# A change to a kernel

A Trainium2 kernel in raw Bass. Each change is traced through the code before it is run; then its result is given, and at the end why.

## The inputs

From the reference program:

~~~python
kernel_name = 'mk_decoder_postln_d1_seqx_r8_3322b9'
~~~

The reference program's inputs, by name, type and shape:

~~~text
x: float32 [8, 256, 128]
ctx_1024: float32 [8, 256, 128]
L0_attn_Wq: float32 [128, 128]
L0_attn_bq: float32 [128]
L0_attn_Wk: float32 [128, 128]
L0_attn_bk: float32 [128]
L0_attn_Wv: float32 [128, 128]
L0_attn_bv: float32 [128]
L0_attn_Wo: float32 [128, 128]
L0_attn_bo: float32 [128]
L0_xattn_Wq: float32 [128, 8]
L0_xattn_bq: float32 [8]
L0_xattn_Wout: float32 [128, 128]
L0_xattn_bout: float32 [128]
L0_ffn_Wg: float32 [8, 128]
L0_ffn_W1: float32 [8, 128, 512]
L0_ffn_W2: float32 [8, 256, 128]
~~~

## The kernel

This version passes the check below. Parts that the changes do not touch are left out, as marked.

~~~python
from contextlib import ExitStack
import concourse.bass as bass
from concourse import mybir
F32 = mybir.dt.float32
F32R = mybir.dt.float32r
F16 = mybir.dt.float16
I32 = mybir.dt.int32
U32 = mybir.dt.uint32
ALU = mybir.AluOpType
ACT = mybir.ActivationFunctionType
AX = mybir.AxisListType
P = 128
B, S, D = 8, 256, 128
N = B * S
NT = N // P
HEADS, DK = 16, 8
XC = 8
TOPK = 11
E, K2 = 8, 2
FF = 256
CAP = N * K2 * 5 // 4 // E
NBLK = CAP // P
GROUPS = [(0, 4), (4, 4), (8, 8)]
DENSE = 2
SPARSE = E - DENSE
LN_EPS = 1e-5
ATT_EPS = 1e-6
ROW = D + E + 2
FAR = 8192
LOW = -3.0e38
W_Q, W_K, W_BQ, W_BK, W_BO, W_XQ, W_V, W_C = 0, 128, 256, 257, 258, 259, 267, 395
W_O, W_OX, W_OR, W_XO, W_G, W_END = 403, 531, 539, 667, 795, 803
V_V, V_QB, V_O, V_XQ, V_XO, V_END = 0, 128, 136, 264, 272, 400
T_ID, T_HEAD, T_SCALE, T_EXP, T_SLOT, T_TOK, T_TRI, T_END = 0, 128, 272, 280, 288, 296, 312, 440
RSQRT_SEED = float(0x5F1FFFF9)
RSQRT_A, RSQRT_B = 0.703952253, 0.703952253 * 2.38924456
RSQRT_OPS = 9
VX = D + XC
ROUNDS = 13
NORM3_DVE = [1, 1, 2, 2]
NORM2_DVE = [2, 0, 3]
ROUND_CTX = [4, 5, 6, 7, 8, 8, 9, 9]
class Order:
    def __init__(self, eng, sem):
        self.eng, self.sem, self.n = eng, sem, 0
    def mark(self, ins):
        self.n += 1
        ins.then_inc(self.sem, 1)
        return self.n
    def wait(self, n):
        self.eng.wait_ge(self.sem, n)
    def done(self, ins):
        self.n += 1
        ins.then_inc(self.sem, 1)
        self.eng.wait_ge(self.sem, self.n)
def units():
    dense = [(e, 4 * g, 4) for g in range(NT // 4) for e in range(DENSE)]
    sparse = [(e, b0, n) for e in range(DENSE, E) for b0, n in ((0, 3), (3, 2))]
    return dense, sparse
def decoder_layer(nc, xt, xr, ctxt, weights, vectors, tables, dft, idft, w1, w2, out):
    ctx = ExitStack()
    with ctx:
        def sb(name, shape, dt=F32):
            return ctx.enter_context(nc.sbuf_tensor(name, shape, dt))
        def sem(name):
            return ctx.enter_context(nc.semaphore(name))
        slots_d = nc.dram_tensor("slots_d", [SPARSE * CAP, ROW], F32, kind="Internal").ap()
        sum_d = nc.dram_tensor("sum_d", [2 * N, D], F32, kind="Internal").ap()
# ... lines 69 to 71 left out
        W = sb("W", [P, W_END])
# ... lines 73 to 80 left out
        ident = tab[:, T_ID:T_ID + P]
        tri16 = sb("tri16", [P, P], F16)
        ones16 = sb("ones16", [P, P], F16)
        NH = 4
# ... lines 85 to 99 left out
        stats = sb("stats", [P, NT, 6])
        mv = sb("mv", [P, NT, 2])
        var = sb("var", [P, NT])
        half = sb("half", [P, NT], I32)
        rs = sb("rs", [P, NT])
        ra = sb("ra", [P, NT])
        nmr = sb("nmr", [P, NT])
# ... lines 107 to 131 left out
        H = NT // 2
        x2g = sb("x2g", [P, NT, ROW])
# ... lines 134 to 152 left out
        slot = sb("slot", [P, NT, 2], U32)
        xe = sb("xe", [P, SPARSE, NBLK, ROW])
        upper = sb("upper", [P, SPARSE, NBLK])
        idx = sb("idx", [P, SPARSE, NBLK], U32)
        xeTh = sb("xeTh", [P, 2, 3 * P], F32R)
        xeTl = sb("xeTl", [P, 2, 3 * P], F32R)
        gel = sb("gel", [P, 2, 4 * P])
        ye = [y[:, :, :].rearrange("p t d -> p (t d)")[:, 0:SPARSE // 2 * NBLK * D].rearrange(
            "p (s b d) -> p s b d", s=SPARSE // 2, b=NBLK) for y in (x, x1)]
        dacc = r
        lower = ctxT[:, :].rearrange("p (t d) -> p t d", d=D)
        higher = x2g[:, :, 0:D]
        res = xT[:, :].rearrange("p (t d) -> p t d", d=D)
        bank = [ctx.enter_context(nc.psum_tensor(f"bank{i}", [P, 512], F32)) for i in range(8)]
        pqk = bank[0][:, :].rearrange("p (a n) -> p a n", a=2)
        pv = bank[1][:, 0:2 * VX].rearrange("p (t n) -> p t n", t=2)
        pkT = bank[2][:, 0:S].rearrange("p (t n) -> p t n", t=2)
        pnum = bank[3][:, :].rearrange("p (t n) -> p t n", t=2)
        poT = bank[4][:, 0:S]
        py = bank[5][:, 0:2 * VX].rearrange("p (t n) -> p t n", t=2)
        pkk = bank[6][:, 0:D + HEADS]
        pkc = bank[7][:, 0:P].rearrange("p (t b c) -> p t b c", t=2, b=B)
        pqb, pcen, pwox = (bank[7][:, P + XC * i:P + XC * (i + 1)] for i in range(3))
        pkf = bank[0][:, P:2 * P].rearrange("p (a n) -> p a n", a=2)
        pqf = bank[1][:, 0:P].rearrange("p (a n) -> p a n", a=2)
        pcorr = bank[3][:, 0:S]
        prT = bank[4][:, 0:P].rearrange("p (h n) -> p h n", h=2)
        pO = [bank[6][:, :].rearrange("p (b n) -> p b n", b=4), bank[7][:, :].rearrange("p (b n) -> p b n", b=4)]
        plg = bank[2][:, 0:H * E].rearrange("p (t e) -> p t e", e=E)
        ppos = bank[2][:, P:P + H * E].rearrange("p (t e) -> p t e", e=E)
        pT = bank[5]
        pT2 = [bank[5], bank[1], bank[5], bank[5]]
        pH = [bank[0], bank[1], bank[3], bank[4]]
        pY = [bank[6][:, :].rearrange("p (t n) -> p t n", n=D), bank[7][:, :].rearrange("p (t n) -> p t n", n=D)]
        ld_w = sem("ld_w")
        ld_w2 = sem("ld_w2")
        ld_vec = sem("ld_vec")
        ld_tab = sem("ld_tab")
        ld_xT = [sem(f"ld_xT{i}") for i in range(4)]
        ld_x = sem("ld_x")
        ld_ctx = sem("ld_ctx")
        ld_dft = sem("ld_dft")
        ld_w1 = sem("ld_w1")
        ld_moe = sem("ld_moe")
        W1_high = sem("W1_high")
        W1_split = sem("W1_split")
        x2T_high = sem("x2T_high")
        x2T_split = sem("x2T_split")
        xeT_split = sem("xeT_split")
# ... lines 202 to 248 left out
        O_raw = sem("O_raw")
        norm2_ready = sem("norm2_ready")
        x2_dve = sem("x2_dve")
        x2_act = sem("x2_act")
        x2T_raw = sem("x2T_raw")
        x2T_copied = sem("x2T_copied")
# ... lines 255 to 264 left out
        idx_ready = sem("idx_ready")
        scattered = sem("scattered")
        ld_slots = [sem(f"ld_slots{e}") for e in range(SPARSE)]
        upper_ready = sem("upper_ready")
        placed_lower = sem("placed_lower")
        placed_upper = sem("placed_upper")
        xeT_raw = sem("xeT_raw")
        xeT_high = sem("xeT_high")
        h_raw = sem("h_raw")
        h_gelu = sem("h_gelu")
        h_ready = sem("h_ready")
        ye_raw = sem("ye_raw")
        ye_taken = sem("ye_taken")
        ld_lower = [sem(f"ld_lower{h}") for h in range(2)]
        ld_upper = [sem(f"ld_upper{g}") for g in range(4)]
        lower_summed = sem("lower_summed")
        summed_dve = sem("summed_dve")
        summed_pool = sem("summed_pool")
        norm3_ready = sem("norm3_ready")
        out_dve = sem("out_dve")
        out_act = sem("out_act")
        out_stored = sem("out_stored")
        dense, sparse = units()
        every = dense + sparse
        DLAG = 2
        def sparse_unit(u):
            return u - len(dense)
        block = ctx.enter_context(nc.Block())
        @block.sync
        def _(sp):
            sp.dma_start(xT[:, 0:512], xt[:, 0:512]).then_inc(ld_xT[0], 16)
            sp.dma_start(vec[:, :], vectors.partition_broadcast(P)).then_inc(ld_vec, 16)
            sp.dma_start(tab[:, :], tables).then_inc(ld_tab, 16)
            sp.dma_start(W[:, W_O:], weights[:, W_O:]).then_inc(ld_w2, 16)
            sp.dma_start(xT[:, 512:1024], xt[:, 512:1024]).then_inc(ld_xT[1], 16)
            sp.dma_start(x[:, :, :], xr.rearrange("(t p) d -> p t d", p=P)).then_inc(ld_x, 16)
            for i in range(2, 4):
                sp.dma_start(xT[:, 512 * i:512 * (i + 1)], xt[:, 512 * i:512 * (i + 1)]).then_inc(ld_xT[i], 16)
            sp.dma_start(ctxT[:, :], ctxt).then_inc(ld_ctx, 16)
            sp.dma_start(fwd[:, :, :], dft).then_inc(ld_dft, 16)
            sp.dma_start(inv[:, :, :], idft).then_inc(ld_dft, 16)
            sp.dma_start(W1[:, :, :], w1.rearrange("e d f -> d e f")).then_inc(ld_w1, 16)
            sp.dma_start(W2[:, :, :, :], w2.rearrange("e (c f) d -> f e c d", f=P)).then_inc(ld_moe, 16)
            sp.wait_ge(xe_set, 1)
            sp.dma_start(slots_d.rearrange("(p n) d -> p (n d)", p=P),
                         xe[:, :, :, :].rearrange("p s b d -> p (s b d)")).then_inc(slots_zeroed, 16)
            sp.dma_start(sum_d.rearrange("(p n) d -> p (n d)", p=P),
                         xe[:, :, :, :].rearrange("p s b d -> p (s b d)")[:, 0:2 * NT * D]).then_inc(sums_begun, 16)
            sp.wait_ge(scattered, 16 * 2 * NT)
            for s in range(SPARSE):
                sp.dma_start(xe[:, s, :, :], slots_d[CAP * s:CAP * (s + 1), :].rearrange("(b p) d -> p b d", p=P)
                             ).then_inc(ld_slots[s], 16)
            sp.wait_ge(placed_lower, 16 * NBLK * (SPARSE - 1))
            for h in range(2):
                sp.dma_start(lower[:, H * h:H * (h + 1), :],
                             sum_d[N // 2 * h:N // 2 * (h + 1), :].rearrange("(t p) d -> p t d", p=P)
                             ).then_inc(ld_lower[h], 16)
            sp.wait_ge(placed_upper, 16 * NBLK)
            for g in range(4):
                sp.dma_start(higher[:, 4 * g:4 * g + 4, :],
                             sum_d[N + 512 * g:N + 512 * (g + 1), :].rearrange("(t p) d -> p t d", p=P)
                             ).then_inc(ld_upper[g], 16)
            for g in range(4):
                sp.wait_ge(out_dve, g + 1)
                sp.wait_ge(out_act, g + 1)
                sp.dma_start(out[512 * g:512 * (g + 1), :].rearrange("(t p) d -> p t d", p=P),
                             res[:, 4 * g:4 * g + 4, :]).then_inc(out_stored, 16)
            sp.wait_ge(out_stored, 64)
        @block.tensor
        def _(pe):
            def keep_warm(n, into=bank[6]):
                for _ in range(n):
                    nc.tensor.matmul(into[:, :].rearrange("p (a n) -> p a n", a=4), ones16[:, :], ones16[:, :].unsqueeze(1).broadcast_to([P, 4, P]),
                                     start=True, stop=True)
            def project_qk(b):
                pe.wait_ge(ld_xT[b // 2], 16)
                if b >= 1:
                    pe.wait_ge(qk_parts, 4 * b)
                for a, w in ((0, W_Q), (1, W_K)):
                    last = nc.tensor.matmul(pqk[:, a, :], W[:, w:w + D], xT[:, S * b:S * (b + 1)], start=True, stop=True)
                last.then_inc(qk_raw, 1)
            def project_v(b):
                if b >= 1:
                    pe.wait_ge(v_biased, b)
                for t in range(2):
                    j = 2 * b + t
                    last = nc.tensor.matmul(pv[:, t, :], xT[:, P * j:P * (j + 1)], W[:, W_V:W_V + VX],
                                            start=True, stop=True)
                last.then_inc(v_raw, 1)
            def turn_k(b):
                pe.wait_ge(qk_phi, b + 1)
                if b == 0:
                    pe.wait_ge(ld_tab, 16)
                if b >= 1:
                    pe.wait_ge(kT_copied, b)
                for t in range(2):
                    last = nc.tensor.transpose(pkT[:, t, :], phi[:, b % 2, 1, P * t:P * (t + 1)], ident)
                last.then_inc(kT_raw, 1)
            def keys_values(b):
# ... lines 364 to 373 left out
            def attend(b):
                pe.wait_ge(kk_masked, b + 1)
                if b >= 1:
                    pe.wait_ge(o_ready, b)
                for t in range(2):
                    last = nc.tensor.matmul(pnum[:, t, 0:D + HEADS], phi[:, b % 2, 0, P * t:P * (t + 1)],
                                            kvm[:, b % 2, :], start=True, stop=True)
                last.then_inc(num_raw, 1)
            def turn_o(b):
                pe.wait_ge(o_ready, b + 1)
                if b >= 1:
                    pe.wait_ge(oT_copied, b)
                for t in range(2):
                    last = nc.tensor.transpose(poT[:, P * t:P * (t + 1)], o[:, b % 2, t, :], ident)
                last.then_inc(oT_raw, 1)
            def project_o(b):
                pe.wait_ge(oT_copied, b + 1)
                if b == 0:
                    pe.wait_ge(wox_copied, 1)
                if b >= 1:
                    pe.wait_ge(y_summed, b)
                for t in range(2):
                    last = nc.tensor.matmul(py[:, t, :], oT[:, b % 2, P * t:P * (t + 1)], W[:, W_O:W_O + VX],
                                            start=True, stop=True)
                last.then_inc(y_raw, 1)
            def project_ctx(b):
                if b == 0:
                    pe.wait_ge(ld_ctx, 16)
                    pe.wait_ge(wox_copied, 1)
                for t in range(2):
                    j = 2 * b + t
                    last = nc.tensor.matmul(pkc[:, t, b, :], ctxT[:, P * j:P * (j + 1)], W[:, W_XQ:W_XQ + XC],
                                            start=True, stop=True)
                last.then_inc(kc_raw, 1)
            def spectrum(into, of):
                for a in range(2):
                    for t in range(2):
                        last = nc.tensor.matmul(into[:, a, :], fwd[:, t, P * a:P * (a + 1)], of[:, t, :],
                                                start=(t == 0), stop=(t == 1))
                return last
            def centre():
                pe.wait_ge(one_set, 1)
                nc.tensor.matmul(pcen, negmean[:, 0:1].broadcast_to([P, P]), W[:, W_XQ:W_XQ + XC], start=True, stop=True
                                 ).then_inc(cen_raw, 1)
            def fold():
                pe.wait_ge(cen_ready, 1)
                nc.tensor.matmul(pqb, W[:, W_BO:W_BO + 1].broadcast_to([P, P]), W[:, W_C:W_C + XC], start=True, stop=True
                                 ).then_inc(fold_raw, 1)
            def bias_o(h):
                nc.tensor.matmul(pO[h], one[0:1, 0:1].broadcast_to([1, P]),
                                 vec[0:1, V_XO:V_XO + D].unsqueeze(1).broadcast_to([1, 4, D]), start=True, stop=False,
                                 skip_group_check=True)
            def fold_o():
                pe.wait_ge(ld_w2, 16)
                pe.wait_ge(fold_copied, 1)
                nc.tensor.matmul(pwox, W[:, W_OR:W_OR + D], W[:, W_C:W_C + XC], start=True, stop=True).then_inc(wox_raw, 1)
            pe.wait_ge(consts_set, 1)
            keep_warm(8)
# ... lines 432 to 470 left out
            pe.wait_ge(spec_ready, 2)
            nc.tensor.matmul(pcorr, s2[:, 0:1].broadcast_to([P, P]), inv[:, 1, :], start=False, stop=True).then_inc(corr_raw, 1)
            bias_o(0)
            bias_o(1)
# ... lines 475 to 489 left out
            def turn_x2(i, g):
                if NORM2_DVE[g]:
                    pe.wait_ge(x2_dve, sum(n > 0 for n in NORM2_DVE[:g + 1]))
                pe.wait_ge(x2_act, g + 1)
                if i >= 2:
                    pe.wait_ge(x2T_copied, i)
                for t in range(4):
                    last = nc.tensor.transpose(pT2[i][:, P * t:P * (t + 1)], x2g[:, 4 * i + t, 0:D], ident)
                last.then_inc(x2T_raw, 1)
            def logits(g):
                t0, n = GROUPS[g]
                pe.wait_ge(x2T_copied, (t0 + n) // 4)
                if g >= 1:
                    pe.wait_ge(pos_copied, g)
                for t in range(n):
                    j = t0 + t
                    last = nc.tensor.matmul(plg[:, t, :], x2T[:, P * j:P * (j + 1)], W[:, W_G:W_G + E],
                                            start=True, stop=True)
                last.then_inc(lg_raw, 1)
            def up(u):
# ... lines 510 to 519 left out
                for f, h in enumerate((0, 2, 1, 3)):
                    if u >= 1:
                        pe.wait_ge(h_gelu if h < 2 else h_ready, 2 * u - 1 + h % 2)
                    wh, wl = W1h[:, e, P * h:P * (h + 1)], W1l[:, e, P * h:P * (h + 1)]
                    nc.tensor.matmul(pH[h][:, 0:P * n], wh, xh, start=True, stop=False)
                    nc.tensor.matmul(pH[h][:, 0:P * n], wh, xl, start=False, stop=False)
                    nc.tensor.matmul(pH[h][:, 0:P * n], wl, xh, start=False, stop=True).then_inc(h_raw, 1)
            def down(u):
                e, t0, n = every[u]
                if u == 0:
                    pe.wait_ge(ld_moe, 16)
                pe.wait_ge(h_ready, 2 * (u + 1))
                if u >= 2:
                    pe.wait_ge(ye_taken, u - 1)
                if u < 2:
                    pe.wait_ge(o2_summed, 4 * (u + 1))
                for t in range(n):
                    for c in range(2):
                        last = nc.tensor.matmul(pY[u % 2][:, t, :], hT[:, u % NH, c, P * t:P * (t + 1)], W2[:, e, c, :],
                                                start=(c == 0), stop=(c == 1))
                last.then_inc(ye_raw, 1)
            def turn_xe(u):
                s = sparse_unit(u)
                e, b0, n = every[u]
                pe.wait_ge(ld_slots[e - DENSE], 16)
                if s >= 1:
                    pe.wait_ge(xeT_split, s)
                for t in range(n):
                    last = nc.tensor.transpose(pT[:, P * t:P * (t + 1)], xe[:, e - DENSE, b0 + t, 0:D], ident)
                last.then_inc(xeT_raw, 1)
            def places(g):
# ... lines 551 to 555 left out
                for i in range(t0):
                    nc.tensor.matmul(ppos[:, 0:n, :], ones16[:, :], m16[:, i:i + 1, :].broadcast_to([P, n, E]),
                                     start=(i == 0), stop=False, skip_group_check=True)
                nc.tensor.matmul(ppos[:, 0:n, :], tri16[:, :], m16[:, t0:t0 + n, :], start=(g == 0), stop=False,
                                 skip_group_check=True)
                for i in range(n - 1):
                    last = nc.tensor.matmul(ppos[:, i + 1:n, :], ones16[:, :],
                                            m16[:, t0 + i:t0 + i + 1, :].broadcast_to([P, n - 1 - i, E]),
                                            start=False, stop=(i == n - 2), skip_group_check=True)
                last.then_inc(pos_raw, 1)
            keep_warm(16, bank[0])
            turn_x2(0, 0)
            keep_warm(4, bank[0])
            logits(0)
            keep_warm(9, bank[0])
            turn_x2(1, 1)
            keep_warm(3, bank[0])
            places(0)
            for u in range(len(dense)):
                up(u)
                if u == 0:
# ... lines 577 to 583 left out
                if u >= DLAG:
                    down(u - DLAG)
                if u == 2:
                    places(2)
            n = len(dense)
            down(n - 2)
            turn_xe(n)
            down(n - 1)
            for u in range(n, len(every)):
                if u + 1 < len(every):
                    turn_xe(u + 1)
                up(u)
                if u > n:
                    down(u - 1)
            down(len(every) - 1)
        @block.scalar
        def _(act):
            def qk_part(b, a):
                act.wait_ge(qk_raw, b + 1)
                if b >= 2:
                    act.wait_ge(qk_phi, b - 1)
                bias = W[:, W_BQ + a:W_BQ + a + 1]
                nc.scalar.activation(qke[:, b % 2, a, :], pqk[:, a, :], ACT.Exp, bias=bias).then_inc(qk_parts, 1)
                nc.scalar.activation(qkr[:, b % 2, a, :], pqk[:, a, :], ACT.Relu, bias=bias).then_inc(qk_parts, 1)
            def copy_kT(b):
                act.wait_ge(kT_raw, b + 1)
                if b >= 2:
                    act.wait_ge(kk_raw, b - 1)
                nc.scalar.activation(kphi[:, b % 2, :, :], pkT, ACT.Copy).then_inc(kT_copied, 1)
            def copy_oT(b):
                act.wait_ge(oT_raw, b + 1)
                if b >= 2:
                    act.wait_ge(y_raw, b - 1)
                nc.scalar.activation(oT[:, b % 2, :], poT, ACT.Copy).then_inc(oT_copied, 1)
            nc.scalar.dma_start(W[:, 0:W_O], weights[:, 0:W_O]).then_inc(ld_w, 16)
            act.wait_ge(one_set, 1)
            nc.scalar.activation(warm[:, :], one[:, :], ACT.Exp)
            act.wait_ge(ld_w, 16)
            for i in range(ROUNDS):
                if i < B:
# ... lines 624 to 630 left out
                if 9 <= i <= 10:
                    if i == 9:
                        act.wait_ge(ld_w1, 16)
                    for e in range(4 * i - 36, 4 * i - 32):
                        nc.scalar.activation(W1h[:, e, :], W1[:, e, :], ACT.Copy).then_inc(W1_high, 1)
            def norm1(g):
                act.wait_ge(norm1_ready, 1)
                for t in range(4 * g, 4 * g + 4):
                    ins = nc.scalar.activation(x1[:, t, :], r[:, t, :], ACT.Identity, scale=rs[:, t:t + 1], bias=nmr[:, t:t + 1])
                    if t % 2:
                        ins.then_inc(x1_act, 1)
            def scale_k():
                act.wait_ge(kf_raw, 1)
                for to, a, c in ((k1[:, 0, :], 0, 0), (k1[:, 1, :], 1, 1), (k2[:, 0, :], 1, 2), (k2[:, 1, :], 0, 1),
                                 (va[:, 0, :], 0, 4), (va[:, 1, :], 1, 5), (vb[:, 0, :], 1, 5), (vb[:, 1, :], 0, 6)):
                    ins = nc.scalar.activation(to, pkf[:, a, :], ACT.Copy, scale=tab[:, T_SCALE + c:T_SCALE + c + 1])
                ins.then_inc(kf_scaled, 1)
            scale_k()
            for g in range(4):
                norm1(g)
            act.wait_ge(top_ready, 1)
            nc.scalar.activation(cexp[:, :], pcorr, ACT.Exp, bias=ntop[:, 0:1]).then_inc(c_exp, 1)
            def norm(to, tiles, count, n, done):
                act.wait_ge(count, n)
                for t in tiles:
                    last = nc.scalar.activation(to(t), r[:, t, :], ACT.Identity, scale=rs[:, t:t + 1], bias=nmr[:, t:t + 1])
                last.then_inc(done, 1)
            def copy_x2T(i):
                act.wait_ge(x2T_raw, i + 1)
                nc.scalar.activation(x2T[:, 512 * i:512 * (i + 1)], pT2[i][:, :], ACT.Copy).then_inc(x2T_copied, 1)
            def high_x2T(i):
                act.wait_ge(x2T_copied, i + 1)
                if i >= 2:
                    act.wait_ge(h_raw, 4 * DENSE * (i - 1))
                nc.scalar.activation(x2Th[:, i % 2, :], x2T[:, 512 * i:512 * (i + 1)], ACT.Copy).then_inc(x2T_high, 1)
            def norm2(g):
                t0, n = GROUPS[g]
                norm(lambda t: x2g[:, t, 0:D], range(t0 + NORM2_DVE[g], t0 + n), norm2_ready, g + 1, x2_act)
            def gates(g):
                act.wait_ge(diff_ready, g + 1)
                t0, n = GROUPS[g]
                nc.scalar.activation(th[:, t0:t0 + n], gd[:, t0:t0 + n], ACT.Tanh, scale=0.5).then_inc(gate_tanh, 1)
            def gelu(u):
                e, t0, n = every[u]
                for c in range(2):
                    act.wait_ge(h_raw, 4 * u + (1 if c == 0 else 3))
                    if u >= 1:
                        act.wait_ge(h_ready, 2 * u - 1 + c)
                    nc.scalar.activation(gel[:, c, 0:P * n], pH[c][:, 0:P * n], ACT.Gelu).then_inc(h_gelu, 1)
            def copy_xe(u):
                s = sparse_unit(u)
                e, b0, n = every[u]
                act.wait_ge(xeT_raw, s + 1)
                if s >= 2:
                    act.wait_ge(h_raw, 4 * (u - 1))
                nc.scalar.activation(xeTh[:, u % 2, 0:P * n], pT[:, 0:P * n], ACT.Copy).then_inc(xeT_high, 1)
            norm2(0)
# ... lines 688 to 697 left out
            copy_x2T(2)
            copy_x2T(3)
            high_x2T(2)
            gelu(2)
            gates(2)
            gelu(3)
            high_x2T(3)
            for u in range(4, len(dense)):
                gelu(u)
            n = len(dense)
            copy_xe(n)
            for u in range(n, len(every)):
                if u + 1 < len(every):
                    copy_xe(u + 1)
                gelu(u)
            for g in range(4):
                norm(lambda t: res[:, t, :], range(4 * g + NORM3_DVE[g], 4 * g + 4), norm3_ready, g // 2 + 1, out_act)
        @block.gpsimd
        def _(pool):
            order = Order(pool, pool_o)
            nc.gpsimd.memset(ones16[:, :], 1.0).then_inc(consts_set, 1)
            nc.gpsimd.memset(negmean[:, :], -1.0 / D)
            nc.gpsimd.memset(one[:, :], 1.0).then_inc(one_set, 1)
            nc.gpsimd.memset(v[:, :, :, 0:HEADS], 1.0).then_inc(ones_set, 1)
            nc.gpsimd.memset(xe[:, :, :, :], 0.0).then_inc(xe_set, 1)
            pool.wait_ge(ld_tab, 16)
            order.done(nc.gpsimd.tensor_copy(x2g[:, :, D + E:D + E + 1].rearrange("p t o -> p (t o)"), tab[:, T_TOK:T_TOK + NT]))
            def bias_x(b):
                j = 2 * b
                nc.gpsimd.tensor_tensor(x[:, j:j + 2, :], x[:, j:j + 2, :],
                                        vec[:, V_O:V_O + D].unsqueeze(1).broadcast_to([P, 2, D]), ALU.add).then_inc(xbias, 1)
            pool.wait_ge(ld_x, 16)
            pool.wait_ge(ld_vec, 16)
            for b in range(B):
                bias_x(b)
            def scatter(g):
                pool.wait_ge(slots_ready, g + 1)
                pool.wait_ge(gates_ready, g + 1)
                if NORM2_DVE[g]:
                    pool.wait_ge(x2_dve, sum(n > 0 for n in NORM2_DVE[:g + 1]))
                pool.wait_ge(x2_act, g + 1)
                t0, n = GROUPS[g]
                for t in range(t0, t0 + n):
                    for k in range(2):
                        nc.gpsimd.indirect_dma_start(
                            slots_d[:, :], bass.IndirectOffsetOnAxis(ap=slot[:, t, k:k + 1], axis=0),
                            x2g[:, t, :], None, bounds_check=SPARSE * CAP - 1, oob_is_err=False
                        ).then_inc(scattered, 16)
            def add_rows(u):
                e, b0, n = every[u]
                s = e - DENSE
                pool.wait_ge(idx_ready, s + 1)
                pool.wait_ge(ye_taken, u + 1)
                for b in range(b0, b0 + n):
                    nc.gpsimd.indirect_dma_start(
                        sum_d[:, :], bass.IndirectOffsetOnAxis(ap=idx[:, s, b:b + 1], axis=0),
                        ye[s // 3][:, s % 3, b, :], None, bounds_check=2 * N - 1, oob_is_err=False
                        ).then_inc(placed_upper if e == E - 1 else placed_lower, 16)
            pool.wait_ge(slots_zeroed, 16)
            for g in range(len(GROUPS)):
                scatter(g)
            pool.wait_ge(sums_begun, 16)
            for u in range(len(dense), len(every)):
                add_rows(u)
            for g in (2, 3):
                pool.wait_ge(lower_summed, g + 1)
                pool.wait_ge(ld_upper[g], 16)
                nc.gpsimd.tensor_tensor(r[:, 4 * g:4 * g + 4, :], r[:, 4 * g:4 * g + 4, :],
                                        higher[:, 4 * g:4 * g + 4, :], ALU.add).then_inc(summed_pool, 1)
        @block.vector
        def _(dve):
            order = Order(dve, dve_o)
            tt, ts, stt = nc.vector.tensor_tensor, nc.vector.tensor_scalar, nc.vector.scalar_tensor_tensor
            def bias_v(b):
                dve.wait_ge(v_raw, b + 1)
                if b == 0:
                    dve.wait_ge(fold_copied, 1)
                if b >= 4:
                    dve.wait_ge(kk_raw, b - 3)
                tt(v[:, b % 4, :, HEADS:], pv, vec[:, V_V:V_V + VX].unsqueeze(1).broadcast_to([P, 2, VX]),
                   ALU.add).then_inc(v_biased, 1)
            def phi_qk(b):
                dve.wait_ge(qk_parts, 4 * (b + 1))
                if b >= 2:
                    dve.wait_ge(kT_raw, b - 1)
                    dve.wait_ge(num_raw, b - 1)
                stt(phi[:, b % 2, :, :], qke[:, b % 2, :, :], 1.0, qkr[:, b % 2, :, :], ALU.min, ALU.add).then_inc(qk_phi, 1)
            def mask_kk(b):
                dve.wait_ge(kk_raw, b + 1)
                if b == 0:
                    dve.wait_ge(ld_tab, 16)
                if b >= 2:
                    dve.wait_ge(num_raw, b - 1)
                tt(kvm[:, b % 2, HEADS:], pkk[:, HEADS:], tab[:, T_HEAD + HEADS:T_HEAD + HEADS + D], ALU.mult)
                stt(kvm[:, b % 2, 0:HEADS], pkk[:, 0:HEADS], ATT_EPS, tab[:, T_HEAD:T_HEAD + HEADS],
                    ALU.add, ALU.mult).then_inc(kk_masked, 1)
            def normaliser(b):
                dve.wait_ge(num_raw, b + 1)
                return order.mark(ts(z0[:, :, :], pnum[:, :, 0:HEADS], ATT_EPS, None, ALU.add))
            def normaliser_inverse(after):
                order.wait(after)
                return order.mark(nc.vector.reciprocal(z1[:, :, :], z0[:, :, :]))
            def normalise(b, after):
                if b >= 2:
                    dve.wait_ge(oT_raw, b - 1)
                order.wait(after)
                tt(o[:, b % 2, :, :].rearrange("p t (h c) -> p t h c", c=DK),
                   pnum[:, :, HEADS:HEADS + D].rearrange("p t (h c) -> p t h c", c=DK),
                   z1[:, :, :].unsqueeze(3).broadcast_to([P, 2, HEADS, DK]), ALU.mult).then_inc(o_ready, 1)
            def residual1(b):
                dve.wait_ge(y_raw, b + 1)
                dve.wait_ge(xbias, b + 1)
                j = 2 * b
                tt(r[:, j:j + 2, :], py[:, :, 0:D], x[:, j:j + 2, :], ALU.add)
                dve.wait_ge(v_biased, b + 1)
                tt(qr[:, j:j + 2, :], py[:, :, D:], v[:, b % 4, :, HEADS + D:], ALU.add).then_inc(y_summed, 1)
            def statistics(t0, t1, count, n):
                dve.wait_ge(count, n)
                for t in range(t0, t1):
                    last = nc.vector.bn_stats(stats[:, t, :], r[:, t, :])
                return order.mark(last)
            def moments(t0, t1, after):
                order.wait(after)
                for t in range(t0, t1):
                    last = nc.vector.bn_aggr(mv[:, t, :], stats[:, t, :])
                return order.mark(last)
            def rsqrt_step(k, t0, t1, after, done=None):
                v, h, y, a = var[:, t0:t1], half[:, t0:t1], rs[:, t0:t1], ra[:, t0:t1]
                order.wait(after)
                if k == 0:
                    ins = ts(v, mv[:, t0:t1, 1:2].rearrange("p t o -> p (t o)"), LN_EPS, None, ALU.add)
                elif k == 1:
                    ins = ts(h, v.bitcast(I32), 1, None, ALU.logical_shift_right)
                elif k == 2:
                    ins = ts(y.bitcast(I32), h, -1.0, RSQRT_SEED, ALU.mult, ALU.add)
                elif k == 3:
                    ins = stt(a, y, -RSQRT_A, y, ALU.mult, ALU.mult)
                elif k == 5:
                    ins = stt(y, a, RSQRT_B, y, ALU.add, ALU.mult)
                elif k == 6:
                    ins = stt(a, y, -0.5, y, ALU.mult, ALU.mult)
                elif k == 8:
                    ins = stt(y, a, 1.5000003, y, ALU.add, ALU.mult)
                else:
                    ins = tt(a, a, v, ALU.mult)
                if done:
                    ins.then_inc(done, 1)
                    return None
                return order.mark(ins)
            def shift(t0, t1, after):
                order.wait(after)
                return stt(nmr[:, t0:t1], mv[:, t0:t1, 0:1].rearrange("p t o -> p (t o)"), -1.0, rs[:, t0:t1],
                           ALU.mult, ALU.mult)
            def apply_norm(to, t):
                return ts(to(t), r[:, t, :], mv[:, t, 0:1], rs[:, t:t + 1], ALU.subtract, ALU.mult)
            def centre():
                dve.wait_ge(cen_raw, 1)
                tt(W[:, W_C:W_C + XC], W[:, W_XQ:W_XQ + XC], pcen, ALU.add).then_inc(cen_ready, 1)
            def fold():
                dve.wait_ge(fold_raw, 1)
                nc.vector.tensor_copy(vec[:, V_QB:V_QB + XC], pqb).then_inc(fold_copied, 1)
            def split_w1(e):
                dve.wait_ge(W1_high, e + 1)
                tt(W1l[:, e, :], W1[:, e, :], W1h[:, e, :].bitcast(F32), ALU.subtract).then_inc(W1_split, 1)
            def fold_o():
                dve.wait_ge(wox_raw, 1)
                nc.vector.tensor_copy(W[:, W_OX:W_OX + XC], pwox).then_inc(wox_copied, 1)
            dve.wait_ge(ld_vec, 16)
            dve.wait_ge(ld_w, 16)
            centre()
            stats_n, moments_n = 0, 0
            for i in range(ROUNDS):
# ... lines 870 to 891 left out
                if i == 1:
                    nc.vector.tensor_copy(tri16[:, :], tab[:, T_TRI:T_TRI + P]).then_inc(consts_set, 1)
                if i == 9:
                    dve.wait_ge(kc_raw, B)
# ... lines 896 to 922 left out
            order.done(nc.vector.match_replace(corr1[:, :], top1[:, :], pcorr, LOW))
            ts(ntop[:, :], top1[:, 0:1], -1.0, None, ALU.mult).then_inc(top_ready, 1)
            order.done(nc.vector.max(top2[:, :], corr1[:, :]))
            order.done(nc.vector.memset(top2[:, TOPK - 8:], LOW))
# ... lines 927 to 945 left out
            def residual2(b):
                if b % 4 == 0:
                    dve.wait_ge(O_raw, b // 4 + 1)
                dve.wait_ge(x1_act, b + 1)
                j = 2 * b
                tt(r[:, j:j + 2, :], x1[:, j:j + 2, :],
                   pO[b // 4][:, b % 4:b % 4 + 1, :].broadcast_to([P, 2, D]), ALU.add).then_inc(o2_summed, 1)
            def sum_piece(g, k):
                t0, n = GROUPS[g]
                if k < n // 2:
                    residual2(t0 // 2 + k)
                    return None
                t = t0 + k - n // 2
                dve.wait_ge(o2_summed, t // 2 + 1)
                return order.mark(nc.vector.bn_stats(stats[:, t, :], r[:, t, :]))
            def norm2(g, last):
                t0, n = GROUPS[g]
                more = GROUPS[g + 1][1] * 3 // 2 if g + 1 < len(GROUPS) else 0
                done = 0
                at = moments(t0, t0 + n, last)
                for k in range(RSQRT_OPS):
                    at = rsqrt_step(k, t0, t0 + n, at)
                    if done < more and k >= RSQRT_OPS - more:
                        last = sum_piece(g + 1, done)
                        done += 1
                shift(t0, t0 + n, at).then_inc(norm2_ready, 1)
                for t in range(t0, t0 + NORM2_DVE[g]):
                    ins = apply_norm(lambda t: x2g[:, t, 0:D], t)
                if NORM2_DVE[g]:
                    ins.then_inc(x2_dve, 1)
                return last, done
            def gating(u):
                e, t0, n = every[u]
                for c in range(2):
                    dve.wait_ge(h_gelu, 2 * u + 1 + c)
                    dve.wait_ge(h_raw, 4 * u + (2 if c == 0 else 4))
                    if u >= NH:
                        dve.wait_ge(ye_raw, u - NH + 1)
                    tt(hT[:, u % NH, c, 0:P * n], pH[2 + c][:, 0:P * n], gel[:, c, 0:P * n], ALU.mult).then_inc(h_ready, 1)
            def picks(g):
                t0, n = GROUPS[g]
                T = slice(t0, t0 + n)
                dve.wait_ge(lg_raw, g + 1)
                nc.vector.tensor_copy(lg[:, T, :], plg[:, 0:n, :]).then_inc(lg_copied, 1)
                dve.wait_ge(lg_copied, g + 1)
                for t in range(t0, t0 + n):
                    last = nc.vector.max(top[:, t, :], lg[:, t, :])
                order.done(last)
                tt(gd[:, T], top[:, T, 1:2].rearrange("p t o -> p (t o)"), top[:, T, 0:1].rearrange("p t o -> p (t o)"),
                   ALU.subtract).then_inc(diff_ready, 1)
                for t in range(t0, t0 + n):
                    last = nc.vector.max_index(topi[:, t, :], top[:, t, :], lg[:, t, :])
# ... lines 998 to 1007 left out
            def slots_and_gates(g):
                t0, n = GROUPS[g]
                T = slice(t0, t0 + n)
                dve.wait_ge(gate_tanh, g + 1)
                g_n = order.mark(tt(gate[:, T, :], side[:, T, :], th[:, T].unsqueeze(2).broadcast_to([P, n, E]), ALU.mult))
                dve.wait_ge(pos_raw, g + 1)
                nc.vector.tensor_copy(place[:, T, :], ppos[:, 0:n, :]).then_inc(pos_copied, 1)
                order.wait(g_n)
                g_n = order.mark(tt(gate[:, T, :], gate[:, T, :], pair[:, T, :], ALU.add))
# ... lines 1017 to 1021 left out
                s_n = order.mark(tt(sv[:, T, :], sv[:, T, :], over[:, T, :], ALU.add))
                tt(x2g[:, T, D:D + E], gate[:, T, :], place[:, T, :], ALU.mult).then_inc(gates_ready, 1)
                order.wait(s_n)
                for k in range(2):
                    ins = tt(ohs[:, T, k, :], oh[:, T, k, :], sv[:, T, :], ALU.mult)
                order.done(ins)
                order.done(nc.vector.tensor_reduce(slot_f[:, T, :].rearrange("p t k -> p (t k)"),
                                                   ohs[:, T, :, :].rearrange("p t k e -> p (t k) e"), AX.X, ALU.add))
                nc.vector.tensor_copy(slot[:, T, :], slot_f[:, T, :]).then_inc(slots_ready, 1)
            def split_x2T(i):
                dve.wait_ge(x2T_high, i + 1)
                if i >= 2:
                    dve.wait_ge(h_raw, 4 * DENSE * (i - 1))
                tt(x2Tl[:, i % 2, :], x2T[:, 512 * i:512 * (i + 1)], x2Th[:, i % 2, :].bitcast(F32), ALU.subtract
                   ).then_inc(x2T_split, 1)
            def split_xeT(u):
                e, b0, n = every[u]
                s = sparse_unit(u)
                dve.wait_ge(xeT_high, s + 1)
                if s >= 2:
                    dve.wait_ge(h_raw, 4 * (u - 1))
                tt(xeTl[:, u % 2, 0:P * n], pT[:, 0:P * n], xeTh[:, u % 2, 0:P * n].bitcast(F32), ALU.subtract
                   ).then_inc(xeT_split, 1)
            def take_dense(u):
                e, t0, n = every[u]
                dve.wait_ge(ye_raw, u + 1)
                dve.wait_ge(gates_ready, min(len(GROUPS), 1 + t0 // 4))
                if u >= 1:
                    dve.wait_ge(ye_taken, u)
                for t in range(n):
                    j = t0 + t
                    base = x2g[:, j, 0:D] if e == 0 else dacc[:, j, :]
                    last = stt(dacc[:, j, :], pY[u % 2][:, t, :], x2g[:, j, D + e:D + e + 1], base, ALU.mult, ALU.add)
                last.then_inc(ye_taken, 1)
            def take_sparse(u):
                e, b0, n = every[u]
                s = e - DENSE
                if b0 == 0:
                    dve.wait_ge(ld_slots[s], 16)
                    ts(upper[:, s, :], xe[:, s, :, D + E + 1], float(e), float(N), ALU.is_equal, ALU.mult
                       ).then_inc(upper_ready, 1)
                    dve.wait_ge(upper_ready, s + 1)
                    stt(idx[:, s, :], xe[:, s, :, D + E], float(FAR), upper[:, s, :], ALU.add, ALU.add
                        ).then_inc(idx_ready, 1)
                dve.wait_ge(ye_raw, u + 1)
                tt(ye[s // 3][:, s % 3, b0:b0 + n, :], pY[u % 2][:, 0:n, :],
                   xe[:, s, b0:b0 + n, D + e:D + e + 1].broadcast_to([P, n, D]), ALU.mult).then_inc(ye_taken, 1)
            for k in range(6):
                last = sum_piece(0, k)
# ... lines 1071 to 1088 left out
            gating(3)
            for u in range(4, len(dense)):
                take_dense(u - 3)
                gating(u)
                if u == 4:
                    split_x2T(3)
            take_dense(len(dense) - 3)
            n = len(dense)
            take_dense(n - 2)
            split_xeT(n)
            take_dense(n - 1)
            for u in range(n, len(every)):
                if u + 1 < len(every):
                    split_xeT(u + 1)
                gating(u)
                if u > n:
                    take_sparse(u - 1)
            take_sparse(len(every) - 1)
            def norm3(g):
                for t in range(4 * g, 4 * g + NORM3_DVE[g]):
                    ins = apply_norm(lambda t: res[:, t, :], t)
                ins.then_inc(out_dve, 1)
            def bn3(t):
                dve.wait_ge(summed_dve if t < H else summed_pool, t % H // 4 + 1)
                return order.mark(nc.vector.bn_stats(stats[:, t, :], r[:, t, :]))
            dve.wait_ge(ye_taken, len(every))
            for g in range(4):
                if g % 2 == 0:
                    dve.wait_ge(ld_lower[g // 2], 16)
                tt(r[:, 4 * g:4 * g + 4, :], dacc[:, 4 * g:4 * g + 4, :], lower[:, 4 * g:4 * g + 4, :], ALU.add
                   ).then_inc(lower_summed, 1)
            for g in range(2):
                dve.wait_ge(lower_summed, g + 1)
                dve.wait_ge(ld_upper[g], 16)
                tt(r[:, 4 * g:4 * g + 4, :], r[:, 4 * g:4 * g + 4, :], higher[:, 4 * g:4 * g + 4, :], ALU.add
                   ).then_inc(summed_dve, 1)
            for t in range(H):
                last = bn3(t)
            n = moments(0, H, last)
            for k in range(RSQRT_OPS):
                n = rsqrt_step(k, 0, H, n)
                if k < H:
                    last = bn3(H + k)
            shift(0, H, n).then_inc(norm3_ready, 1)
            n = moments(H, NT, last)
            for k in range(RSQRT_OPS):
                n = rsqrt_step(k, H, NT, n)
                if k < 2:
                    norm3(k)
            shift(H, NT, n).then_inc(norm3_ready, 1)
            norm3(2)
            norm3(3)
def kernel(x, ctx_1024, L0_attn_Wq, L0_attn_bq, L0_attn_Wk, L0_attn_bk, L0_attn_Wv, L0_attn_bv, L0_attn_Wo,
           L0_attn_bo, L0_xattn_Wq, L0_xattn_bq, L0_xattn_Wout, L0_xattn_bout, L0_ffn_Wg, L0_ffn_W1, L0_ffn_W2):
    import numpy as np
    import concourse.bacc as bacc
    from concourse.bass_utils import run_bass_kernel_spmd
    a = np.asarray
    xr = np.ascontiguousarray(a(x).reshape(N, D))
    weights = np.concatenate([a(L0_attn_Wq).T, a(L0_attn_Wk).T, a(L0_attn_bq).reshape(D, 1),
                              a(L0_attn_bk).reshape(D, 1), a(L0_attn_bo).reshape(D, 1), a(L0_xattn_Wq),
                              a(L0_attn_Wv).T, np.zeros((D, XC), np.float32),
                              a(L0_attn_Wo).T, np.zeros((D, XC), np.float32), a(L0_attn_Wo),
                              a(L0_xattn_Wout), a(L0_ffn_Wg).T], axis=1)
    vectors = np.concatenate([a(L0_attn_bv), np.zeros(XC, np.float32), a(L0_attn_bo), a(L0_xattn_bq), a(L0_xattn_bout)])
    p = np.arange(P)[:, None]
    tab = np.zeros((P, T_END), np.float32)
    tab[:, T_ID:T_ID + P] = np.eye(P)
    tab[:, T_HEAD:T_HEAD + HEADS] = p // DK == np.arange(HEADS)[None]
    tab[:, T_HEAD + HEADS:T_HEAD + HEADS + D] = p // DK == np.arange(D)[None] // DK
    scale = np.where(p[:, 0] == 0, 1.0, 2.0) / S
    rest = np.where(p[:, 0] == 0, 0.0, 1.0)
    mean = 1.0 / (B * XC)
    for i, c in enumerate([scale * mean, scale * rest * mean, -scale * rest * mean, scale * (1 - rest) * mean,
                           scale, scale * rest, -scale * rest, scale * (1 - rest)]):
        tab[:, T_SCALE + i] = c
    tab[:, T_EXP:T_EXP + E] = np.arange(E)
    tab[:, T_SLOT:T_SLOT + E] = np.where(np.arange(E) < DENSE, FAR, CAP * (np.arange(E) - DENSE))
    tab[:, T_TOK:T_TOK + NT] = p + P * np.arange(NT)[None] - FAR
    tab[:, T_TRI:T_TRI + P] = p < np.arange(P)[None]
    time, turn = np.arange(S)[:, None], np.arange(P)[None]
    angle = 2 * np.pi * ((time * turn) % S) / S
    basis = np.concatenate([np.cos(angle), np.sin(angle)], axis=1)
    basis[:, P] = 1 - 2 * (np.arange(S) % 2)
    dft = basis.reshape(2, P, S).transpose(1, 0, 2)
    idft = basis.T.reshape(2, P, S).transpose(1, 0, 2)
    arrays = {
        "xt": np.ascontiguousarray(xr.T), "xr": xr, "ctxt": np.ascontiguousarray(a(ctx_1024).reshape(N, D).T),
        "weights": np.ascontiguousarray(weights), "vectors": vectors, "tables": tab,
        "dft": np.ascontiguousarray(dft.astype(np.float32)), "idft": np.ascontiguousarray(idft.astype(np.float32)),
        "w1": np.ascontiguousarray(a(L0_ffn_W1)), "w2": np.ascontiguousarray(a(L0_ffn_W2)),
    }
    nc = bacc.Bacc("TRN2", target_bir_lowering=False, num_devices=1)
    args = [nc.dram_tensor(f"in_{name}", v.shape, mybir.dt.from_np(v.dtype), kind="ExternalInput").ap()
            for name, v in arrays.items()]
    out = nc.dram_tensor("out", (N, D), F32, kind="ExternalOutput").ap()
    decoder_layer(nc, *args, out)
    got = run_bass_kernel_spmd(nc, [{f"in_{name}": v for name, v in arrays.items()}], core_ids=[0])
    return got.results[0]["out"].reshape(B, S, D)
~~~

## The check

Each version is built for the chip and then run in the instruction-level simulator with its race detector on. The run must end, and the outputs must be finite and agree with the reference within bounds. A version can fail by a data race, a semaphore race, a deadlock, NaN or inf, wrong values, a read of memory that it has not written, or a refusal by the build. The simulator fills memory that was never written with NaN and refuses most reads of bytes that still belong to an earlier tile. The race detector takes semaphore waits and drains, with what follows from them, as order. Queue order serves between TensorE's matmuls and transposes, except in the row-tile case below; on another engine it does not order a compute instruction's write after an earlier compute instruction's read, whatever the distance. It also counts as data races, when nothing orders them, two engines on one PSUM bank and 32-partition quadrant, reads included; two matmuls from different row tiles of one tiling mode into one bank and quadrant; and two Pool instructions in which different Q7 cores both read or both write the same 16 partitions, the cores being counted from each operand's start partition. A wait on an engine's compute instruction covers its earlier compute instructions. Most reads of SBUF or PSUM bytes last written under another tensor's name are refused, padding included.

## Change 1, to the kernel above

~~~diff
--- before.py
+++ after.py
@@ -37,7 +37,6 @@
 RSQRT_OPS = 9
 VX = D + XC
 ROUNDS = 13
-NORM3_DVE = [1, 1, 2, 2]
 NORM2_DVE = [2, 0, 3]
 ROUND_CTX = [4, 5, 6, 7, 8, 8, 9, 9]
 class Order:
@@ -183,6 +182,7 @@
         pT = bank[5]
         pT2 = [bank[5], bank[1], bank[5], bank[5]]
         pH = [bank[0], bank[1], bank[3], bank[4]]
+        pR = [bank[i][:, :].rearrange("p (t d) -> p t d", d=D) for i in (2, 5, 0, 1)]
         pY = [bank[6][:, :].rearrange("p (t n) -> p t n", n=D), bank[7][:, :].rearrange("p (t n) -> p t n", n=D)]
         ld_w = sem("ld_w")
         ld_w2 = sem("ld_w2")
@@ -277,9 +277,7 @@
         ye_taken = sem("ye_taken")
         ld_lower = [sem(f"ld_lower{h}") for h in range(2)]
         ld_upper = [sem(f"ld_upper{g}") for g in range(4)]
-        lower_summed = sem("lower_summed")
-        summed_dve = sem("summed_dve")
-        summed_pool = sem("summed_pool")
+        sum_raw = sem("sum_raw")
         norm3_ready = sem("norm3_ready")
         out_dve = sem("out_dve")
         out_act = sem("out_act")
@@ -320,13 +318,15 @@
                              sum_d[N // 2 * h:N // 2 * (h + 1), :].rearrange("(t p) d -> p t d", p=P)
                              ).then_inc(ld_lower[h], 16)
             sp.wait_ge(placed_upper, 16 * NBLK)
-            for g in range(4):
+            for g in (0, 2):
                 sp.dma_start(higher[:, 4 * g:4 * g + 4, :],
                              sum_d[N + 512 * g:N + 512 * (g + 1), :].rearrange("(t p) d -> p t d", p=P)
                              ).then_inc(ld_upper[g], 16)
             for g in range(4):
-                sp.wait_ge(out_dve, g + 1)
-                sp.wait_ge(out_act, g + 1)
+                if g < 3:
+                    sp.wait_ge(out_act, g + 1)
+                else:
+                    sp.wait_ge(out_dve, 1)
                 sp.dma_start(out[512 * g:512 * (g + 1), :].rearrange("(t p) d -> p t d", p=P),
                              res[:, 4 * g:4 * g + 4, :]).then_inc(out_stored, 16)
             sp.wait_ge(out_stored, 64)
@@ -596,6 +596,18 @@
                 if u > n:
                     down(u - 1)
             down(len(every) - 1)
+            pe.wait_ge(ye_taken, 1 + max(i for i, unit in enumerate(every) if unit[0] < DENSE))
+            for g in range(4):
+                nc.tensor.matmul(pR[g], ident, dacc[:, 4 * g:4 * g + 4, :], start=True, stop=False, skip_group_check=True)
+            keep_warm(12, bank[3])
+            for g in range(4):
+                pe.wait_ge(ld_lower[g // 2], 16)
+                nc.tensor.matmul(pR[g], ident, lower[:, 4 * g:4 * g + 4, :], start=False, stop=False, skip_group_check=True)
+            keep_warm(6, bank[3])
+            for g in range(4):
+                pe.wait_ge(ld_upper[g], 16)
+                nc.tensor.matmul(pR[g], ident, higher[:, 4 * g:4 * g + 4, :], start=False, stop=True, skip_group_check=True
+                                 ).then_inc(sum_raw, 1)
         @block.scalar
         def _(act):
             def qk_part(b, a):
@@ -650,10 +662,10 @@
                 norm1(g)
             act.wait_ge(top_ready, 1)
             nc.scalar.activation(cexp[:, :], pcorr, ACT.Exp, bias=ntop[:, 0:1]).then_inc(c_exp, 1)
-            def norm(to, tiles, count, n, done):
+            def norm(to, of, tiles, count, n, done):
                 act.wait_ge(count, n)
                 for t in tiles:
-                    last = nc.scalar.activation(to(t), r[:, t, :], ACT.Identity, scale=rs[:, t:t + 1], bias=nmr[:, t:t + 1])
+                    last = nc.scalar.activation(to(t), of(t), ACT.Identity, scale=rs[:, t:t + 1], bias=nmr[:, t:t + 1])
                 last.then_inc(done, 1)
             def copy_x2T(i):
                 act.wait_ge(x2T_raw, i + 1)
@@ -665,7 +677,7 @@
                 nc.scalar.activation(x2Th[:, i % 2, :], x2T[:, 512 * i:512 * (i + 1)], ACT.Copy).then_inc(x2T_high, 1)
             def norm2(g):
                 t0, n = GROUPS[g]
-                norm(lambda t: x2g[:, t, 0:D], range(t0 + NORM2_DVE[g], t0 + n), norm2_ready, g + 1, x2_act)
+                norm(lambda t: x2g[:, t, 0:D], lambda t: r[:, t, :], range(t0 + NORM2_DVE[g], t0 + n), norm2_ready, g + 1, x2_act)
             def gates(g):
                 act.wait_ge(diff_ready, g + 1)
                 t0, n = GROUPS[g]
@@ -710,8 +722,14 @@
                 if u + 1 < len(every):
                     copy_xe(u + 1)
                 gelu(u)
-            for g in range(4):
-                norm(lambda t: res[:, t, :], range(4 * g + NORM3_DVE[g], 4 * g + 4), norm3_ready, g // 2 + 1, out_act)
+            act.wait_ge(placed_upper, 16 * NBLK)
+            for g in (1, 3):
+                nc.scalar.dma_start(higher[:, 4 * g:4 * g + 4, :],
+                                    sum_d[N + 512 * g:N + 512 * (g + 1), :].rearrange("(t p) d -> p t d", p=P)
+                                    ).then_inc(ld_upper[g], 16)
+            for g in range(3):
+                norm(lambda t: res[:, t, :], lambda t: pR[t // 4][:, t % 4, :], range(4 * g, 4 * g + 4),
+                     norm3_ready, g // 2 + 1, out_act)
         @block.gpsimd
         def _(pool):
             order = Order(pool, pool_o)
@@ -759,11 +777,6 @@
             pool.wait_ge(sums_begun, 16)
             for u in range(len(dense), len(every)):
                 add_rows(u)
-            for g in (2, 3):
-                pool.wait_ge(lower_summed, g + 1)
-                pool.wait_ge(ld_upper[g], 16)
-                nc.gpsimd.tensor_tensor(r[:, 4 * g:4 * g + 4, :], r[:, 4 * g:4 * g + 4, :],
-                                        higher[:, 4 * g:4 * g + 4, :], ALU.add).then_inc(summed_pool, 1)
         @block.vector
         def _(dve):
             order = Order(dve, dve_o)
@@ -1105,23 +1118,12 @@
                     take_sparse(u - 1)
             take_sparse(len(every) - 1)
             def norm3(g):
-                for t in range(4 * g, 4 * g + NORM3_DVE[g]):
-                    ins = apply_norm(lambda t: res[:, t, :], t)
+                for t in range(4 * g, 4 * g + 4):
+                    ins = ts(res[:, t, :], pR[g][:, t % 4, :], mv[:, t, 0:1], rs[:, t:t + 1], ALU.subtract, ALU.mult)
                 ins.then_inc(out_dve, 1)
             def bn3(t):
-                dve.wait_ge(summed_dve if t < H else summed_pool, t % H // 4 + 1)
-                return order.mark(nc.vector.bn_stats(stats[:, t, :], r[:, t, :]))
-            dve.wait_ge(ye_taken, len(every))
-            for g in range(4):
-                if g % 2 == 0:
-                    dve.wait_ge(ld_lower[g // 2], 16)
-                tt(r[:, 4 * g:4 * g + 4, :], dacc[:, 4 * g:4 * g + 4, :], lower[:, 4 * g:4 * g + 4, :], ALU.add
-                   ).then_inc(lower_summed, 1)
-            for g in range(2):
-                dve.wait_ge(lower_summed, g + 1)
-                dve.wait_ge(ld_upper[g], 16)
-                tt(r[:, 4 * g:4 * g + 4, :], r[:, 4 * g:4 * g + 4, :], higher[:, 4 * g:4 * g + 4, :], ALU.add
-                   ).then_inc(summed_dve, 1)
+                dve.wait_ge(sum_raw, t // 4 + 1)
+                return order.mark(nc.vector.bn_stats(stats[:, t, :], pR[t // 4][:, t % 4, :]))
             for t in range(H):
                 last = bn3(t)
             n = moments(0, H, last)
@@ -1133,10 +1135,7 @@
             n = moments(H, NT, last)
             for k in range(RSQRT_OPS):
                 n = rsqrt_step(k, H, NT, n)
-                if k < 2:
-                    norm3(k)
             shift(H, NT, n).then_inc(norm3_ready, 1)
-            norm3(2)
             norm3(3)
 def kernel(x, ctx_1024, L0_attn_Wq, L0_attn_bq, L0_attn_Wk, L0_attn_bk, L0_attn_Wv, L0_attn_bv, L0_attn_Wo,
            L0_attn_bo, L0_xattn_Wq, L0_xattn_bq, L0_xattn_Wout, L0_xattn_bout, L0_ffn_Wg, L0_ffn_W1, L0_ffn_W2):
~~~

### Trace

1. The diff, hunk by hunk.
   - The `NORM3_DVE` table goes.
   - `pR` is new: banks 2, 5, 0, 1 viewed as [P, 4, 128].
   - `lower_summed`, `summed_dve` and `summed_pool` go. `sum_raw` arrives.
   - SP loads `higher` for g = 0, 2 only. Output stores wait on `out_act` for g < 3 and on `out_dve` 1 for g = 3.
   - PE gains 12 identity matmuls (`dacc`, `lower`, `higher`) into `pR`, plus `keep_warm` into bank 3.
   - ACT `norm` takes a source function, and `norm2` passes `r`.
   - ACT waits for `placed_upper`, loads `higher` for g = 1, 3, then normalises groups 0 to 2 from `pR`.
   - Pool loses its adds for groups 2, 3.
   - DVE loses its adds and the wait `ye_taken >= len(every)`. `bn3` and `norm3` read `pR`. Only `norm3(3)` remains, after the second `shift`.

2. Removed names. `NORM3_DVE` is used only in ACT's last loop and in DVE's `norm3`, and both are rewritten. The three removed semaphores have no printed user left. `norm2` supplies all six arguments of the new `norm`.

3. Operands of the new matmuls. The stationary operand is `ident`, fp32 [128,128]. The moving operand is fp32 [128, 4, 128], 512 columns; for `higher` the tile step is ROW = 138 elements, within each partition. The output is 512 fp32, exactly one 2 KiB bank. `bias_o` already streams 512 fp32 columns in this shape. The types and sizes are legal.

4. Accumulation. For each bank the sequence is `start=True` (dacc), `start=False` (lower), `start=False, stop=True` (higher). The groups for g = 0..3 are open together, but in four different banks. `keep_warm` uses bank 3, outside (2, 5, 0, 1). The Trainium skill's PSUM page says the first matmul's flag clears bits only in its own bank, so no group loses its partial sum.

5. Are the old uses of those banks finished? There are 8 dense and 12 sparse units, so `len(every)` = 20. `down(19)` waits `h_ready >= 40`, the last `gating(19)`. That instruction waited `h_gelu` up to 40, so ACT has finished banks 0 and 1. DVE's own read of bank 3 is that instruction. `split_xeT(19)` is earlier on DVE and waited `xeT_high` 12, so bank 5 is free on both engines. The `ppos` read in bank 2, `nc.vector.tensor_copy(place[:, T, :], ppos...)`, and the `plg` copy are earlier on DVE too. The `h_ready` wait covers them all.

6. Is `dacc` complete? PE waits `ye_taken >= 1 + 7 = 8`, the increment of `take_dense(7)`. Units 0..7 cover tiles 0-3, 4-7, 8-11, 12-15 for e = 0 then e = 1. No later instruction writes `r`, since the DVE and Pool adds are gone.

7. `lower` and `higher` on the PE. For g = 0, 1 the wait is `ld_lower[0]`, for g = 2, 3 `ld_lower[1]`. For `higher` each g has its own `ld_upper[g]`, incremented by SP for 0, 2 and by ACT for 1, 3, each once by 16. All four are met. Loads and reads use the names `ctxT` and `x2g`, so they match.

8. Could the ACT load overwrite `x2g` bytes still being read? The readers are DVE's `take_dense`, PE's transposes and the scatter DMAs. ACT waits `placed_upper >= 80`. Those five DMAs are issued by Pool after `ye_taken` 19 and 20, which follow all dense takes. DVE also waited `ld_slots[5]`, which SP issued only after `scattered >= 512`. The SBUF side of the new load is ordered.

9. Is the DRAM side of that load ordered? ACT's lines are `act.wait_ge(placed_upper, 16 * NBLK)` and a read of `sum_d[N + 512 * g:N + 512 * (g + 1), :]` with g = 1, 3, rows 2560-3071 and 3584-4095. Besides SP's zero fill, the writers are `add_rows`, with `.then_inc(placed_upper if e == E - 1 else placed_lower, 16)`. Expert 7 raises `placed_upper`; experts 2 to 6 raise `placed_lower`, 25 DMAs in total, 400.

10. Do experts 2 to 6 write the upper half? `upper` is `ts(..., float(e), float(N), ALU.is_equal, ALU.mult)`, evaluated for every sparse e. A row whose column D+E+1 equals e goes to token + 2048. The line that fills that column is left out. Still, a token routed to two experts from 2..6 needs two distinct rows, and SP reads the lower half after `placed_lower` alone, so expert 7 writes only the upper half. A token with picks 3 and 5, say, then has its expert-5 row in the upper half, counted on `placed_lower`.

11. Does anything else give ACT that order? SP's path has `sp.wait_ge(placed_lower, 16 * NBLK * (SPARSE - 1))` = 400, then `placed_upper` 80, so its reads for g = 0, 2 are covered. ACT has no `placed_lower` wait, and its preceding waits are those of `gelu(19)`. Pool issues unit 17's DMAs, then waits `idx_ready` 6 and `ye_taken` 19 before unit 18's; it never waits `placed_lower`. DVE and PE do not wait it either before that point. So nothing from the completion of the expert 2..6 DMAs reaches ACT.

12. Could the shared Pool queue serve as order? The Trainium skill's DMA page states that a later descriptor's completion does not guarantee that an earlier one has finished writing, that nothing orders DMAs across the 16 engines, and that a dependent DMA must wait on the first one's semaphore. Expert 7's ten-block gap makes a stale value unlikely in timing, but supplies no order. (The count is corrected: expert 7 has five blocks, 3 + 2.) This leaves write-then-read accesses to the same `sum_d` rows unordered.

13. Would a footprint of all of `sum_d` per indirect write change that reading? SP's lower-half load already runs unordered with expert 7's writes, in a version that passes. The check must therefore go by rows actually touched, or not see these writes. By rows, the pair in step 11 can meet for any token whose higher pick is 2..6 and whose index lies in 512-1023 or 1536-2047.

14. PSUM sharing in the tail. `bn3(0..7)` read banks 2, 5 after `sum_raw` 1, 2, and `bn3(8..15)` read banks 0, 1 after 3, 4. All sixteen precede `shift(0, H)` on DVE, since k < 8 lies inside nine steps. ACT's groups 0, 1 start at `norm3_ready` 1 on banks 2, 5, with DVE done there. ACT's group 2 waits 2 and reads bank 0, while `norm3(3)` reads bank 1. These do not conflict.

15. `norm3(3)` reads `rs[12..15]` and `mv`. `shift(H, NT, n)` waited on the last rsqrt step, so both are ordered. It has one PSUM tensor input and SBUF pointer scalars, which is legal. ACT's `rs` and `nmr` are covered by `norm3_ready`.

16. Stores. `out_act` reaches 1, 2, 3 for groups 0..2 and `out_dve` reaches 1 for group 3; `out_stored` reaches 64. There is no cycle: ACT's `placed_upper` wait depends on Pool, DVE and PE work that needs nothing after ACT's `gelu(19)`.

17. Weighing. The PE, PSUM and SBUF parts hold. The one fault is ACT's read of the upper half of `sum_d` with no order after the experts 2..6 writes. Values would probably still be right in simulated time, so a race report should come first. The doubt is whether the detector follows indirect DRAM writes, or counts the Pool queue's order. The forecast is a data race.

Verdict before the run: it fails with a data race (chance of passing: 32 in 100).

### Result

The version passed the check. It also gave the right result on a Trainium2 chip.

## Why change 1 passed

A near version failed with a data race:

~~~text
PsumBankConflict: PSUM bank conflict (core 0): DVE READ(bank2) and the earlier Activation READ(bank2) both use PSUM bank 2, partitions 0-31, and nothing orders them: the earlier instruction is Activation instruction #162 and engine DVE is only synchronized with Activation instructions through #157.
Prior Instruction I-1496 : ACT Activation out=[dt.float32@xT_set+384:[[2048, 128], [1, 128]]] in=[dt.float32@bank2_set+384:[[512, 128], [1, 128]], dt.float32@nmr_set+3:[[16, 128], [1, 1]], dt.float32@rs_set+3:[[16, 128], [1, 1]], 0] func=ActivationFunctionType.Identity  update:S[out_act]++1
[cut]
~~~

From that version to this one:

~~~diff
--- before.py
+++ after.py
@@ -38,5 +38,4 @@
 VX = D + XC
 ROUNDS = 13
-NORM3_DVE = [1, 1, 2, 2]
 NORM2_DVE = [2, 0, 3]
 ROUND_CTX = [4, 5, 6, 7, 8, 8, 9, 9]
@@ -325,6 +324,8 @@
                              ).then_inc(ld_upper[g], 16)
             for g in range(4):
-                sp.wait_ge(out_dve, g + 1)
-                sp.wait_ge(out_act, g + 1)
+                if g < 3:
+                    sp.wait_ge(out_act, g + 1)
+                else:
+                    sp.wait_ge(out_dve, 1)
                 sp.dma_start(out[512 * g:512 * (g + 1), :].rearrange("(t p) d -> p t d", p=P),
                              res[:, 4 * g:4 * g + 4, :]).then_inc(out_stored, 16)
@@ -727,6 +728,6 @@
                                     sum_d[N + 512 * g:N + 512 * (g + 1), :].rearrange("(t p) d -> p t d", p=P)
                                     ).then_inc(ld_upper[g], 16)
-            for g in range(4):
-                norm(lambda t: res[:, t, :], lambda t: pR[t // 4][:, t % 4, :], range(4 * g + NORM3_DVE[g], 4 * g + 4),
+            for g in range(3):
+                norm(lambda t: res[:, t, :], lambda t: pR[t // 4][:, t % 4, :], range(4 * g, 4 * g + 4),
                      norm3_ready, g // 2 + 1, out_act)
         @block.gpsimd
@@ -1118,5 +1119,5 @@
             take_sparse(len(every) - 1)
             def norm3(g):
-                for t in range(4 * g, 4 * g + NORM3_DVE[g]):
+                for t in range(4 * g, 4 * g + 4):
                     ins = ts(res[:, t, :], pR[g][:, t % 4, :], mv[:, t, 0:1], rs[:, t:t + 1], ALU.subtract, ALU.mult)
                 ins.then_inc(out_dve, 1)
@@ -1135,8 +1136,5 @@
             for k in range(RSQRT_OPS):
                 n = rsqrt_step(k, H, NT, n)
-                if k < 2:
-                    norm3(k)
             shift(H, NT, n).then_inc(norm3_ready, 1)
-            norm3(2)
             norm3(3)
 def kernel(x, ctx_1024, L0_attn_Wq, L0_attn_bq, L0_attn_Wk, L0_attn_bk, L0_attn_Wv, L0_attn_bv, L0_attn_Wo,
~~~

The easiest break is two engines reading one `pR` bank. The rule is in the check: two engines on one PSUM bank and quadrant race, reads included. The Trainium skill's PSUM page reports the same collision on the chip.

In the near version `NORM3_DVE = [1, 1, 2, 2]` split every bank: ACT took tiles 1 to 3 of group 0 while DVE's `norm3(0)` took tile 0. The message shows this: ACT's read at `bank2_set+384` (tile 3, `rs_set+3`) against a DVE read of bank 2, with DVE synchronized only through ACT #157, not #162.

Here ACT runs `for g in range(3)` on banks 2, 5, 0, and DVE runs only `norm3(3)` on bank 1. All sixteen `bn3` reads precede the first `norm3_ready`, so they are over before ACT starts.

The other risk is ACT's load of `higher` after `placed_upper` alone. Expert 7's DMAs are the last on the Pool queue, and all five must complete (80). By the DMA page, every SWDGE DMA has all 16 engines post a strongly ordered +1, which lands after that engine's earlier writes, so the rows of experts 2 to 6 have landed too. That this is how the detector saw it is likely.

The trace in hindsight. Steps 11 and 12 went wrong. Step 11 ended with "nothing from the completion of the expert 2..6 DMAs reaches ACT"; step 12 took from the DMA page that data descriptors may finish out of order, that nothing orders DMAs across the engines, and that a dependent DMA waits on a semaphore. Neither checked what a full semaphore count means on the Pool queue.

The same page says the increment is strongly ordered across an engine's queues, and that on SWDGE all 16 engines post it whatever the shape. Its warning about a k = 1 DMA is for HWDGE. With `add_rows` running expert 7 last and `act.wait_ge(placed_upper, 16 * NBLK)` asking for all 80, the order could be derived beforehand.

The fault feared in steps 11 to 13 is therefore not in the passing version. Step 14 was right and closed the bank risk that the near version met. Step 5 has a harmless slip: the instruction that brings `h_ready` to 40 reads `pH[3]`, bank 4; bank 3 is read by the one before it, which the same wait covers.

To carry over. When a DMA load waits only for the last of several Pool-queue DMAs, check whether that DMA's full count, posted by all 16 engines as strongly ordered writes, already covers the earlier ones. When work on PSUM is split between ACT and DVE, check that it is split by bank, or that something orders the two engines' accesses to a shared bank.
